# A change to a kernel

A Trainium2 kernel in raw Bass. Each change is traced through the code before it is run; then its result is given, and at the end why.

## The inputs

The reference program's inputs, by name, type and shape:

~~~text
x: float32 [64, 64, 128]
ctx_1024: float32 [64, 64, 128]
L0_xattn_Wq: float32 [64, 64]
L0_xattn_bq: float32 [64]
L0_xattn_Wk: float32 [64, 64]
L0_xattn_bk: float32 [64]
L0_xattn_Wv: float32 [64, 64]
L0_xattn_bv: float32 [64]
L0_xattn_Wo: float32 [64, 64]
L0_xattn_bo: float32 [64]
L0_ffn_Wq: float32 [128, 128]
L0_ffn_Wk: float32 [128, 128]
L0_ffn_Wv: float32 [128, 128]
L0_ffn_Wo: float32 [128, 128]
L0_ffn_Wff: float32 [128, 128]
L1_xattn_Wq: float32 [128, 128]
L1_xattn_bq: float32 [128]
L1_xattn_Wk: float32 [128, 128]
L1_xattn_bk: float32 [128]
L1_xattn_Wv: float32 [128, 128]
L1_xattn_bv: float32 [128]
L1_xattn_Wo: float32 [128, 128]
L1_xattn_bo: float32 [128]
L1_ffn_gate_w: float32 [8, 128]
L1_ffn_w1: float32 [8, 128, 352]
L1_ffn_w2: float32 [8, 352, 128]
L1_ffn_w3: float32 [8, 128, 352]
L2_xattn_Wq: float32 [128, 512]
L2_xattn_Wk: float32 [128, 512]
L2_xattn_Wv: float32 [128, 512]
L2_xattn_Wo: float32 [512, 128]
L2_xattn_bo: float32 [128]
L2_ffn_Wr: float32 [128, 8]
L2_ffn_br: float32 [8]
L2_ffn_W1: float32 [8, 128, 512]
L2_ffn_b1: float32 [8, 512]
L2_ffn_W2: float32 [8, 512, 128]
L2_ffn_b2: float32 [8, 128]
L3_xattn_Wq1: float32 [128, 128]
L3_xattn_Wk1: float32 [128, 128]
L3_xattn_Wv1: float32 [128, 128]
L3_xattn_Wq2: float32 [128, 128]
L3_xattn_Wk2: float32 [128, 128]
L3_xattn_Wv2: float32 [128, 128]
L3_xattn_fc1_w: float32 [128, 128]
L3_xattn_fc1_b: float32 [128]
L3_xattn_fc2_w: float32 [128, 128]
L3_xattn_fc2_b: float32 [128]
L3_xattn_ln1_g: float32 [128]
L3_xattn_ln1_b: float32 [128]
L3_xattn_ln2_g: float32 [128]
L3_xattn_ln2_b: float32 [128]
L3_xattn_ln3_g: float32 [128]
L3_xattn_ln3_b: float32 [128]
L3_ffn_W_r: float32 [128, 128]
L3_ffn_W_k: float32 [128, 128]
L3_ffn_W_v: float32 [128, 128]
L3_ffn_mu_r: float32 [128]
L3_ffn_mu_k: float32 [128]
~~~

## The kernel

This version passes the check below. Parts that the changes do not touch are left out, as marked.

~~~python
from contextlib import ExitStack
import numpy as np
import concourse.bass as bass
from concourse import mybir
F32 = mybir.dt.float32
BF16 = mybir.dt.bfloat16
U32 = mybir.dt.uint32
I32 = mybir.dt.int32
ALU = mybir.AluOpType
ACT = mybir.ActivationFunctionType
AX = mybir.AxisListType.X
P = 128
B, T, D = 64, 64, 128
NT = B // 2
NTOK = B * T
E = 8
# ... lines 17 to 20 left out
CHUNK = 256
# ... lines 22 to 29 left out
def pipeline(eng, n, steps, straight=False, period=2):
# ... lines 31 to 35 left out
        for lag, fn in steps:
# ... lines 37 to 47 left out
def done(eng, sem, u, per=1):
    eng.wait_ge(sem, per * u + per)
def free(eng, sem, u, bufs=2, per=1):
    if isinstance(u, int) and u < bufs:
        return
    eng.wait_ge(sem, per * u + (per - per * bufs))
def landed(eng, sems, u, p):
    eng.wait_ge(sems[p], 8 * u + (16 - 8 * p))
def pack_layout():
    cols = {}
    at = 0
    for name, n in PACK:
        cols[name] = (at, n)
        at += n
    return cols, at
PACK = [
    ("ident", 128), ("mask4", 4), ("minus12", 4), ("ones4", 128), ("maskB", 8), ("cos", 128), ("sin", 128),
    ("a0_wq", 128), ("a0_wqr", 128), ("a0_wk", 128), ("a0_wkr", 128), ("a0_wv", 128), ("a0_wo", 128),
# ... lines 66 to 72 stand in the diff
    ("a2_wq", 512), ("a2_wk", 512), ("a2_wv", 512), ("a2_wo", 512), ("a2_bo", 128),
    ("f2_wr", 8), ("f2_br", 8),
    ("a3_wq1", 128), ("a3_wk1", 128), ("a3_wv1", 128), ("a3_wq2", 128), ("a3_wk2", 128),
    ("a3_wv2", 128), ("a3_fc1", 128), ("a3_fc2", 128), ("a3_b1", 1), ("a3_b2", 128),
    ("a3_g1", 128), ("a3_c1", 128), ("a3_g2", 128), ("a3_c2", 128), ("a3_g3", 128), ("a3_c3", 128),
    ("f3_wr", 128), ("f3_wk", 128), ("f3_wv", 128), ("f3_mr", 1), ("f3_mk", 1),
]
COLS, PACKW = pack_layout()
FIRST = COLS["ones"][0]
IN_FLIGHT = 4
HEADS = 16
GH = 8
class Net:
# ... lines 86 to 88 left out
    def w(self, name, lo=0, hi=None):
        at, n = COLS[name]
        return self.W[:, at + lo:at + (n if hi is None else hi)]
def opener(net, ctx, stage):
    nc = net.nc
    net.stale, net.current = net.current, []
    def sb(name, shape, dt=F32):
        return ctx.enter_context(nc.sbuf_tensor(f"{stage}_{name}", shape, dt))
    def ps(name, shape, dt=F32):
        return ctx.enter_context(nc.psum_tensor(f"{stage}_{name}", shape, dt))
    def sem(name):
        net.current.append(ctx.enter_context(nc.semaphore(f"{stage}_{name}")))
        return net.current[-1]
    return sb, ps, sem
def clear_stale(net, sp):
    for sem in net.stale:
        sp.sem_clear(sem)
class Bank:
    def __init__(self, n, uses):
        self.n, self.uses, self.order = n, uses, list(uses)
    def take(self, pe, name, u):
        at = self.order.index(name)
        lag = self.uses[name][0]
        before = [(m, u + lag - self.uses[m][0] - (k >= at)) for k, m in enumerate(self.order)]
# ... lines 113 to 119 left out
    def reader_done(self, pe, m, u):
        _, sem, per, nth = self.uses[m]
        pe.wait_ge(sem, per * u + nth)
class LayerNorm:
    def __init__(self, net, sb, sem, xn, xn_used, ready=None):
        self.net, self.xn, self.xn_used = net, xn, xn_used
# ... lines 126 to 129 left out
        self.half = sb("ln_half", [P, 2])
        self.s_half = sem("ln_half")
# ... lines 132 to 135 left out
        self.s_xn = sem("xn")
    def setup(self, pool):
        self.net.nc.gpsimd.memset(self.half[:, 0:1], -0.5).then_inc(self.s_half, 1)
        self.net.nc.gpsimd.memset(self.half[:, 1:2], LN_EPS).then_inc(self.s_half, 1)
        pool.wait_ge(self.s_half, 2)
    def vector_stats(self, dve, u, p):
        nc = self.net.nc
        if self.ready:
            done(dve, self.ready, u)
        free(dve, self.s_moments, u)
        if not isinstance(u, int):
            self.moments_waits(dve, u - 1)
        nc.vector.bn_stats(self.stats[:, p, :], self.net.X[:, u, :]).then_inc(self.s_stats, 1)
# ... lines 149 to 152 left out
    def vector_moments(self, dve, u, p):
        if isinstance(u, int):
            self.moments_waits(dve, u)
        self.net.nc.vector.bn_aggr(self.moments[:, p, :], self.stats[:, p, :]).then_inc(self.s_moments, 1)
    def pool_rstd(self, pool, u, p):
        nc = self.net.nc
        done(pool, self.s_moments, u)
        free(pool, self.s_xn, u)
        nc.gpsimd.tensor_tensor(self.rstd[:, p, 0:1], self.moments[:, p, 1:2], self.half[:, 1:2],
                                ALU.add).then_inc(self.s_vareps, 1)
        done(pool, self.s_vareps, u)
        nc.gpsimd.tensor_tensor(self.rstd[:, p, 1:2], self.rstd[:, p, 0:1], self.half[:, 0:1],
                                ALU.pow).then_inc(self.s_rstd, 1)
    def vector_apply(self, dve, u, p):
        done(dve, self.s_moments, u)
        done(dve, self.s_rstd, u)
        free(dve, self.xn_used, u)
        self.net.nc.vector.tensor_scalar(self.xn[:, p, :], self.net.X[:, u, :], self.moments[:, p, 0:1],
                                         self.rstd[:, p, 1:2], ALU.subtract, ALU.mult
                                         ).then_inc(self.s_xn, 1)
def load_stage(net):
    nc = net.nc
    with ExitStack() as ctx:
        _, _, sem = opener(net, ctx, "load")
        s_first, s_zero = sem("weights"), sem("zero")
# ... lines 178 to 197 left out
def attention0_stage(net):
    nc, X, w = net.nc, net.X, net.w
    SCALE = 8 ** -0.5
    SG, HG, DEEP = 4, 4, 8
    with ExitStack() as ctx:
        sb, ps, sem = opener(net, ctx, "a0")
        xn = sb("xn", [P, 2, D])
# ... lines 205 to 211 left out
        V = sb("V", [P, 2, SG, 160])
        PT = sb("PT", [P, 2, SG, HG, D])
        mx = sb("mx", [P, 2, SG, HG])
# ... lines 215 to 220 left out
        rden = sb("rden", [P, D])
        zT = sb("zT", [P, 2, D])
        S = ps("S", [P, 2, 512])
# ... lines 224 to 227 left out
        pY = ps("pY", [P, 512])
# ... lines 229 to 233 left out
        s_proj, s_v, s_vs = sem("proj"), sem("v"), sem("v_out")
        s_cos, s_sin, s_rot, s_qk, s_msk = sem("cos"), sem("sin"), sem("rot"), sem("qk"), sem("masked")
        s_S, s_mx, s_split = sem("scores"), sem("max"), sem("split")
        s_mt, s_mts, s_ST, s_exp = sem("max_t"), sem("max_t_out"), sem("scores_t"), sem("exp")
        s_o, s_rd, s_zn, s_y, s_x = sem("o"), sem("rden"), sem("zn"), sem("y"), sem("x")
        ln = LayerNorm(net, sb, sem, xn, s_proj)
# ... lines 240 to 244 left out
                def fn(u, p):
                    free(sp, reader, u)
                    sp.dma_start(tile[:, p % 2, :], net.dram["ctx"][2 * u:2 * u + 2] if isinstance(u, int)
                                 else net.dram["ctx"][bass.ds(2 * u, 2)]).then_inc(sems[p % 2], 16)
# ... lines 249 to 294 left out
            nc.vector.tensor_copy(identb[:, :], w("ident")).then_inc(s_tb, 1)
# ... lines 296 to 308 left out
                def fn(u, p):
                    dve.wait_ge(s_S, 2 * u + half + 1)
                    free(dve, s_split, u, per=5)
                    nc.vector.tensor_reduce(mx[:, p % 2, 2 * half:2 * half + 2],
                                            S[:, :, :].rearrange("p g (h k) -> p g h k", k=D), AX, ALU.max
                                            ).then_inc(s_mx, 1)
# ... lines 315 to 331 left out
        def _(act):
# ... lines 333 to 337 left out
            def spread(u, p):
                done(act, s_qk, u)
                free(act, s_ST, u, bufs=DEEP, per=2)
                for j in range(HG):
                    i = nc.scalar.activation(qkM[:, p, :, j, :], qk[:, p], ACT.Copy,
                                             scale=w("mask4")[:, j:j + 1])
                i.then_inc(s_msk, 1)
            def exps(nth):
                def fn(u, p):
                    half = 1 - nth
                    act.wait_ge(s_ST, 2 * u + nth + 1)
                    free(act, s_o, u)
                    nc.scalar.activation(PT[:, p % 2, 2 * half:2 * half + 2].rearrange("p g h k -> p g (h k)"),
                                         ST[:, :, :], ACT.Exp, scale=SCALE).then_inc(s_exp, 1)
                return fn
            def take_v(u, p):
                done(act, s_v, u)
                free(act, s_o, u)
                dst = V[:, p % 2].rearrange("p g (h c) -> p g h c", c=40)[:, :, :, 0:8]
# ... lines 357 to 361 left out
        def _(pe):
# ... lines 363 to 367 left out
            def project(u, p):
# ... lines 369 to 375 left out
                nc.tensor.matmul(pQ[:, 3, :], w("a0_wkr"), cK[:, q, :], start=True, stop=True
                                 ).then_inc(s_proj, 1)
            def scores(half):
                def fn(u, p):
                    done(pe, s_msk, u)
                    if not (isinstance(u, int) and 2 * u + half == 0):
                        pe.wait_ge(s_mx, 2 * u + half)
                    for b in range(2):
                        r = slice(64 * half + 32 * b, 64 * half + 32 * b + 32)
                        i = nc.tensor.matmul(S[:, b, :], qk[r, p, 0, :],
                                             qkM[r, p, 1].rearrange("p h k -> p (h k)"),
                                             start=True, stop=True)
                    i.then_inc(s_S, 1)
                return fn
# ... lines 390 to 393 left out
            def scores_t(nth):
                def fn(u, p):
                    half = 1 - nth
                    if not (isinstance(u, int) and 2 * u + nth == 0):
                        pe.wait_ge(s_exp, 2 * u + nth)
                    for b in range(2):
                        at = 64 * half + 32 * b
# ... lines 401 to 405 left out
                    for j in range(HG):
                        for b in range(2):
                            at = 64 * half + 32 * b
# ... lines 409 to 413 left out
            def values(u, p):
# ... lines 415 to 417 left out
                nc.tensor.matmul(pV, cV[:, p % 2, :], w("a0_wv"), start=True, stop=True).then_inc(s_v, 1)
            def product_v(u, p):
                done(pe, s_exp, u, per=2)
                done(pe, s_vs, u)
                free(pe, s_zn, u, bufs=1)
                q = p % 2
                ones4 = w("ones4").rearrange("p (h c) -> p h c", h=HG)
                for n in range(2):
                    for j in range(HG):
                        for g in range(SG):
                            r = slice(32 * g, 32 * g + 32)
                            i = nc.tensor.matmul(pO[r, D * n:D * n + D], ones4[:, j, :] if n else V[:, q, g, 32 * j:32 * j + 32],
                                                 PT[:, q, g, j, :], start=j == 0, stop=j == HG - 1)
                i.then_inc(s_o, 1)
            def output(u, p):
                done(pe, s_zn, u)
                free(pe, s_x, u, bufs=1)
                nc.tensor.matmul(pY[:, 0:D], w("a0_wo"), zT[:, p % 2, :], start=True, stop=True
                                 ).then_inc(s_y, 1)
            pipeline(pe, NT, [(6, scores(0)), (9, scores_t(0)), (8, transpose_max), (10, product_v),
                              (6, scores(1)), (9, scores_t(1)), (11, output), (8, values), (3, project)],
                     period=DEEP)
# ... lines 440 to 469 stand in the diff
        def _(sp):
            clear_stale(net, sp)
# ... lines 472 to 618 stand in the diff
    with ExitStack() as ctx:
        sb, ps, sem = opener(net, ctx, "n0")
        sq = sb("squares", [P, PART, D])
        root = sb("root", [P, 2, NT])
        inv = sb("inv", [P, 2, NT])
        s_sq, s_ss, s_rt, s_v, s_m, s_g, s_x = [sem(n) for n in (
            "squares", "sums", "root", "factor", "scaled", "gelu", "x")]
# ... lines 626 to 632 left out
        def _(pool):
            for k in range(4):
                pool.wait_ge(s_ss, k)
                nc.gpsimd.tensor_tensor(sq[:, :, :], part(Y, k), part(Y, k), ALU.mult).then_inc(s_sq, 1)
        @block.vector
        def _(dve):
            for k in range(4):
                dve.wait_ge(s_sq, k + 1)
# ... lines 641 to 643 left out
            nc.vector.tensor_scalar(root[:, 0], root[:, 0], L2_EPS, None, ALU.max).then_inc(s_v, 1)
            dve.wait_ge(s_v, 1)
            nc.vector.reciprocal(inv[:, 0], root[:, 0]).then_inc(s_v, 1)
            dve.wait_ge(s_v, 2)
            nc.vector.tensor_tensor(root[:, 1], root[:, 1], inv[:, 0], ALU.mult).then_inc(s_v, 1)
            dve.wait_ge(s_v, 3)
            nc.vector.tensor_scalar(root[:, 1], root[:, 1], L2_EPS, None, ALU.max).then_inc(s_v, 1)
            dve.wait_ge(s_v, 4)
            nc.vector.reciprocal(inv[:, 1], root[:, 1]).then_inc(s_v, 1)
            dve.wait_ge(s_v, 5)
            nc.vector.tensor_tensor(inv[:, 0], inv[:, 0], inv[:, 1], ALU.mult).then_inc(s_v, 1)
            dve.wait_ge(s_v, 6)
            for k in range(4):
                f = inv[:, 0, PART * k:PART * k + PART].unsqueeze(2).broadcast_to([P, PART, D])
                nc.vector.tensor_tensor(part(Y, k), part(Y, k), f, ALU.mult).then_inc(s_m, 1)
            for k in range(4):
                dve.wait_ge(s_g, k + 1)
                nc.vector.tensor_tensor(part(X, k), part(X, k), part(Y, k), ALU.add).then_inc(s_x, 1)
        @block.scalar
        def _(act):
            act.wait_ge(s_ss, 4)
            nc.scalar.activation(root[:, :, :], net.norms[:, :, :], ACT.Sqrt).then_inc(s_rt, 1)
            for k in range(4):
                act.wait_ge(s_m, k + 1)
                nc.scalar.activation(part(Y, k), part(Y, k), ACT.Gelu).then_inc(s_g, 1)
def attention1_stage(net):
    nc, X, w = net.nc, net.X, net.w
    SCALE = 8 ** -0.5
    with ExitStack() as ctx:
        sb, ps, sem = opener(net, ctx, "a1")
        xn = sb("xn", [P, 2, D])
        xT = sb("xT", [P, 2, P])
        cK = sb("cK", [P, 2, P])
        cV = sb("cV", [P, 2, P])
        blk = sb("blk", [P, 2, 2, P])
        spread = sb("spread", [P, 2, 2, GH, T])
        Pr = sb("Pr", [P, 2, 2, GH * T])
        mx = sb("mx", [P, 2, 2, GH])
        V = sb("V", [P, 2, 2, 8, 2, 9])
        PT = sb("PT", [P, 2, 8, P])
        zn = sb("zn", [P, 2, D])
        zT = sb("zT", [P, 2, P])
        rden = sb("rden", [P, 2, HEADS, 1])
        allow = sb("allow", [P, T], BF16)
        identb = sb("identb", [P, P], BF16)
        S = ps("S", [P, 2, 512])
        PTp = ps("PTp", [P, 2, 512])
        pXY, pA, pVZ, pO = [ps(n, [P, 512]) for n in ("pXY", "pA", "pVZ", "pO")]
        pX, pY, pV, pZ = pXY[:, 0:128], pXY[:, 128:256], pVZ[:, 0:128], pVZ[:, 128:256]
        s_ones, s_zero, s_tb = sem("ones"), sem("zero"), sem("tables")
        s_cK = [sem("cK_even"), sem("cK_odd")]
        s_cV = [sem("cV_even"), sem("cV_odd")]
        s_xt, s_xts, s_proj = sem("xt"), sem("xt_out"), sem("proj")
        s_blk, s_spread = sem("blk"), sem("spread")
        s_S, s_mx, s_sub, s_exp = sem("scores"), sem("max"), sem("sub"), sem("exp")
        s_pt, s_pts, s_v, s_vs = sem("pt"), sem("pt_out"), sem("v"), sem("v_out")
        s_o, s_rd, s_zn, s_zt, s_zts = sem("o"), sem("rden"), sem("zn"), sem("zt"), sem("zt_out")
        s_y, s_add, s_x = sem("y"), sem("added"), sem("x")
        ln = LayerNorm(net, sb, sem, xn, s_xt)
        block = ctx.enter_context(nc.Block())
        @block.sync
        def _(sp):
            clear_stale(net, sp)
            def load_for(tile, sems, reader):
                def fn(u, p):
                    free(sp, reader, u)
                    sp.dma_start(tile[:, p, :], net.dram["ctxT"][u]).then_inc(sems[p], 16)
# ... lines 711 to 723 left out
        def _(dve):
            mask = w("maskB").unsqueeze(2).broadcast_to([P, GH, T])
            nc.vector.tensor_copy(allow[:, :], w("allow1")).then_inc(s_tb, 1)
            nc.vector.tensor_copy(identb[:, :], w("ident")).then_inc(s_tb, 1)
            def take_spread(u, p):
                done(dve, s_blk, u)
                free(dve, s_S, u, per=2)
                for g in range(2):
                    src = pA[:, 384 + T * g:384 + T * g + T].unsqueeze(1).broadcast_to([P, GH, T])
                    i = nc.vector.scalar_tensor_tensor(spread[:, p, g], src, w("a1_bk")[:, g:g + 1],
                                                       mask, ALU.add, ALU.mult)
                i.then_inc(s_spread, 1)
            def softmax(g):
                def fn(u, p):
                    Sg = S[:, g, :].rearrange("p (h k) -> p h k", k=T)
                    dve.wait_ge(s_S, 2 * u + g + 1)
                    nc.vector.tensor_reduce(mx[:, p, g, :], Sg, AX, ALU.max).then_inc(s_mx, 1)
                    dve.wait_ge(s_mx, 2 * u + g + 1)
                    free(dve, s_pt, u, per=2)
                    nc.vector.tensor_tensor(Pr[:, p, g, :].rearrange("p (h k) -> p h k", k=T), Sg,
                                            mx[:, p, g, :].unsqueeze(2).broadcast_to([P, GH, T]),
                                            ALU.subtract).then_inc(s_sub, 1)
                return fn
# ... lines 747 to 772 left out
            def take_blk(u, p):
                done(act, s_proj, u)
                free(act, s_S, u, per=2)
                for b in range(2):
                    r = slice(64 * b, 64 * b + 64)
                    for g in range(2):
                        i = nc.scalar.activation(blk[r, p, g, 64 * b:64 * b + 64],
                                                 pA[r, 256 + T * g:256 + T * g + T], ACT.Identity,
                                                 bias=w("a1_bq")[r, g:g + 1])
                i.then_inc(s_blk, 1)
            def exps(g):
                def fn(u, p):
                    act.wait_ge(s_sub, 2 * u + g + 1)
                    nc.scalar.activation(Pr[:, p, g, :], Pr[:, p, g, :], ACT.Exp, scale=SCALE
                                         ).then_inc(s_exp, 1)
# ... lines 788 to 798 left out
                def fn(u, p):
                    free(act, s_o, u)
                    act.wait_ge(s_pt, 2 * u + g + 1)
                    nc.scalar.activation(PT[:, p, 4 * g:4 * g + 4].rearrange("p j q -> p (j q)"),
                                         PTp[:, g, :], ACT.Copy).then_inc(s_pts, 1)
# ... lines 804 to 817 left out
                nc.tensor.transpose(pX, xn[:, p, :], w("ident")).then_inc(s_xt, 1)
# ... lines 819 to 844 left out
                def fn(u, p):
                    pe.wait_ge(s_exp, 2 * u + g + 1)
                    if not (isinstance(u, int) and u == 0):
                        pe.wait_ge(s_pts, 2 * u + (g - 1))
                    for j in range(4):
                        i = nc.tensor.transpose(PTp[:, g, P * j:P * j + P],
                                                Pr[:, p, g, P * j:P * j + P], w("ident"))
                    i.then_inc(s_pt, 1)
# ... lines 853 to 881 left out
                nc.tensor.transpose(pZ, zn[:, p, :], w("ident")).then_inc(s_zt, 1)
# ... lines 883 to 892 left out
    SCALE = 64 ** -0.5
    with ExitStack() as ctx:
        sb, ps, sem = opener(net, ctx, "a2")
        xn = sb("xn", [P, 2, D])
        xT = sb("xT", [P, 2, P])
# ... lines 898 to 901 left out
        V = sb("V", [P, 2, 2, 4, 2, 65])
        Pr = sb("Pr", [P, 2, 512])
        PT = sb("PT", [P, 2, 4, P])
        mx = sb("mx", [P, 2, 8])
        rden = sb("rden", [P, 2, 2, 4, 1])
        zn = sb("zn", [P, 2, 512])
        zT = sb("zT", [P, 2, 4, P])
        S, pQ, pK, pV, pT, pZ = [ps(n, [P, 512]) for n in ("S", "pQ", "pK", "pV", "pT", "pZ")]
        pO = ps("pO", [P, 2, 512])
        s_ones, s_zero = sem("ones"), sem("zero")
        s_cK = [sem("cK_even"), sem("cK_odd")]
        s_cV = [sem("cV_even"), sem("cV_odd")]
        s_xt, s_xts, s_q, s_qs, s_k, s_ks = [sem(n) for n in ("xt", "xt_out", "q", "q_out", "k", "k_out")]
        s_v, s_vs, s_S, s_mx, s_sub, s_exp = [sem(n) for n in ("v", "v_out", "scores", "max", "sub", "exp")]
        s_pt, s_pts, s_o, s_rd, s_zn = [sem(n) for n in ("pt", "pt_out", "o", "rden", "zn")]
        s_zt, s_zts, s_y, s_add, s_x = [sem(n) for n in ("zt", "zt_out", "y", "bias_added", "x")]
        combine = Combine(net, net.routing, sem)
        ln = LayerNorm(net, sb, sem, xn, s_xt, combine.s_x)
# ... lines 920 to 924 left out
                def fn(u, p):
                    free(sp, reader, u)
                    sp.dma_start(tile[:, p, :], net.dram["ctxT"][u]).then_inc(sems[p], 16)
# ... lines 928 to 951 left out
            def softmax(u, p):
                Sh = S[:, :].rearrange("p (h k) -> p h k", k=T)
                done(dve, s_S, u)
                nc.vector.tensor_reduce(mx[:, p, :], Sh, AX, ALU.max).then_inc(s_mx, 1)
                done(dve, s_mx, u)
                free(dve, s_pt, u)
                nc.vector.tensor_tensor(Pr[:, p, :].rearrange("p (h k) -> p h k", k=T), Sh,
                                        mx[:, p, :].unsqueeze(2).broadcast_to([P, 8, T]),
                                        ALU.subtract).then_inc(s_sub, 1)
# ... lines 961 to 1020 left out
                nc.tensor.transpose(pQ[:, 0:128], xn[:, p, :], w("ident")).then_inc(s_xt, 1)
# ... lines 1022 to 1044 left out
            def scores(u, p):
                done(pe, s_qs, u)
                done(pe, s_ks, u)
                free(pe, s_sub, u, bufs=1)
                for b in range(2):
                    r = slice(64 * b, 64 * b + 64)
                    for j in range(4):
                        i = nc.tensor.matmul(S[r, P * j:P * j + P], q[:, p, j, r], k[:, p, j, :, r],
                                             start=True, stop=True)
                i.then_inc(s_S, 1)
# ... lines 1055 to 1058 left out
                    i = nc.tensor.transpose(pT[:, P * j:P * j + P], Pr[:, p, P * j:P * j + P], w("ident"))
# ... lines 1060 to 1075 left out
                    i = nc.tensor.transpose(pZ[:, P * j:P * j + P], zn[:, p, P * j:P * j + P], w("ident"))
# ... lines 1077 to 1090 left out
    def __init__(self, net, sb, sem, name, used=None):
        self.net, self.used = net, used
# ... lines 1093 to 1095 left out
        self.half = sb(name + "_half", [P, 2])
        self.spare = sb(name + "_spare", [1, 1])
        self.s_half, self.s_stats, self.s_spare = sem(name + "_half"), sem(name + "_stats"), sem(name + "_sp")
# ... lines 1099 to 1115 left out
    def pool_rstd(self, pool, u, p):
        nc = self.net.nc
        done(pool, self.s_moments, u)
        nc.gpsimd.tensor_tensor(self.rstd[:, p, :, 0:1], self.moments[:, p, :, 1:2],
                                self.half[:, 1:2].unsqueeze(1).broadcast_to([P, 2, 1]), ALU.add
                                ).then_inc(self.s_vareps, 1)
        done(pool, self.s_vareps, u)
        nc.gpsimd.tensor_tensor(self.rstd[:, p, :, 1:2], self.rstd[:, p, :, 0:1],
                                self.half[:, 0:1].unsqueeze(1).broadcast_to([P, 2, 1]), ALU.pow
                                ).then_inc(self.s_rstd, 1)
    def vector_apply(self, dve, u, p, src, dsts):
        done(dve, self.s_moments, u)
        done(dve, self.s_rstd, u)
        if self.used is not None:
            free(dve, self.used, u)
        for t in range(2):
            for dst in dsts(t):
                i = self.net.nc.vector.tensor_scalar(dst, src(t), self.moments[:, p, t, 0:1],
                                                     self.rstd[:, p, t, 1:2], ALU.subtract, ALU.mult)
        i.then_inc(self.s_out, 1)
# ... lines 1136 to 1145 left out
    nc, X, Y, R, w = net.nc, net.X, net.Y, net.R, net.w
    SCALE = 8 ** -0.5
    i2 = "2" if cross else "1"
    with ExitStack() as ctx:
        sb, ps, sem = opener(net, ctx, "c3" if cross else "s3")
        xs = sb("xs", [P, 2, 2, D])
        xT = sb("xT", [P, 2, 2 * P])
        cT = sb("cT", [P, 2, 2, P]) if cross else None
        qk = sb("qk", [P, 2, 2, 2 * P])
        V = sb("V", [P, NT, D + 1])
# ... lines 1156 to 1159 left out
        mx = sb("mx", [P, 2, 2])
        Pr = sb("Pr", [P, 2, 2, P])
        PT = sb("PT", [P, 2, 2, P])
        rden = sb("rden", [P, 2, 2, 1])
        y = sb("y", [P, 2, 2, D])
        pX, pQ, pV, pS = [ps(n, [P, 512]) for n in ("pX", "pQ", "pV", "pS")]
        pL, pT, pO = [ps(n, [P, 512]) for n in ("pL", "pT", "pO")]
        s_zero, s_ones = sem("zero"), sem("ones")
        s_xs, s_xt, s_xts, s_qk, s_qks, s_v, s_vs = [sem(n) for n in (
            "xs", "xt", "xt_out", "qk", "qk_out", "v", "v_out")]
        s_S, s_Se, s_nz, s_L, s_len, s_pad, s_e1, s_e2, s_mx, s_sub, s_exp = [sem(n) for n in (
            "scores", "scores_out", "nonzero", "first_row", "lengths", "pad", "masked", "masked2",
            "max", "sub", "exp")]
        s_pt, s_pts, s_o, s_rd, s_y, s_g, s_b = [sem(n) for n in (
            "pt", "pt_out", "o", "rden", "y", "gain", "bias")]
# ... lines 1175 to 1317 left out
                    i = nc.tensor.transpose(pX[:, P * t:P * t + P], xs[:, p, t], w("ident"))
# ... lines 1319 to 1335 left out
            def scores(u, p):
                done(pe, s_qks, u)
                free(pe, s_Se, u, bufs=1)
                for t in range(2):
                    for b in range(2):
                        c = slice(P * t + T * b, P * t + T * b + T)
                        i = nc.tensor.matmul(pS[T * b:T * b + T, T * t:T * t + T], qk[:, p, 0, c],
                                             qk[:, p, 1, c], start=True, stop=True)
                i.then_inc(s_S, 1)
# ... lines 1345 to 1353 left out
                    i = nc.tensor.transpose(pT[:, P * t:P * t + P], Pr[:, p, t], w("ident"))
                i.then_inc(s_pt, 1)
            def product_v(u, p):
                done(pe, s_pts, u)
                done(pe, s_vs, u)
                free(pe, s_y, u, bufs=1)
                for t in range(2):
                    i = nc.tensor.matmul(pO[:, (D + 1) * t:(D + 1) * (t + 1)], PT[:, p, t], tile_of(V, u, t),
                                         start=True, stop=True)
                i.then_inc(s_o, 1)
# ... lines 1364 to 1366 left out
    nc, X, Y, w = net.nc, net.X, net.Y, net.w
    xs, xT, h, y = sb("xs", [P, 2, 2, D]), sb("xT", [P, 2, 2 * P]), sb("h", [P, 2, 2 * P]), sb("y", [P, 2, 2, D])
    pX, pH, pO = ps("pX", [P, 512]), ps("pH", [P, 512]), ps("pO", [P, 512])
    s_xs, s_xt, s_xts, s_h, s_hs, s_o, s_y1, s_y, s_g, s_b, s_x = [sem(n) for n in (
        "xs", "xt", "xt_out", "h", "h_out", "o", "y1", "y", "gain", "bias", "x")]
# ... lines 1372 to 1413 left out
                i = nc.tensor.transpose(pX[:, P * t:P * t + P], xs[:, p, t], w("ident"))
# ... lines 1415 to 1432 left out
    xT = sb("xT", [P, 2, 4, T + 1])
# ... lines 1434 to 1437 left out
    pX, pR, pK, pW = [ps(n, [P, 512]) for n in ("pX", "pR", "pK", "pW")]
    s_mu, s_zero, s_xt, s_xts, s_part, s_mix, s_r, s_rs, s_k, s_k1, s_k2, s_w, s_o, s_x = [
        sem(n) for n in ("mu", "zero", "xt", "xt_out", "part", "mix", "r", "r_out", "k", "k1", "k2",
                         "w", "o", "x")]
# ... lines 1442 to 1500 left out
                i = nc.tensor.transpose(pX[:, P * t:P * t + P], xs[:, p, t], w("ident"))
# ... lines 1502 to 1526 left out
        sb, ps, sem = opener(net, ctx, "m3")
# ... lines 1528 to 1550 left out
class Routing:
    def __init__(self, net, first):
        nc, ctx = net.nc, net.ctx
        name = "r1" if first else "r2"
        def sb(n, shape, dt=F32):
            return ctx.enter_context(nc.sbuf_tensor(f"{name}_{n}", shape, dt))
# ... lines 1557 to 1565 left out
    nc, X, R, w = net.nc, net.X, net.R, net.w
    with ExitStack() as ctx:
        sb, ps, sem = opener(net, ctx, "g1" if rt.first else "g2")
        xn, xT = sb("xn", [P, 2, 2, D]), sb("xT", [P, 2, 2 * P])
        pX, pL = ps("pX", [P, 512]), ps("pL", [P, 512])
# ... lines 1571 to 1623 left out
def route_stage(net, rt):
# ... lines 1625 to 1628 left out
    with ExitStack() as ctx:
        sb, ps, sem = opener(net, ctx, "t1" if first else "t2")
        L = rt.logits
# ... lines 1632 to 1774 left out
def experts_stage(net, rt):
# ... lines 1776 to 1784 left out
    NSL = CHUNK // P
# ... lines 1786 to 1914 left out
class Combine:
# ... lines 1916 to 1945 left out
    def add(self, pool, u):
        net = self.net
        self.arrive(pool, u)
        x, rows = net.X[:, u, :], (net.Y[:, u, :], net.R[:, u, :])
# ... lines 1950 to 1982 left out
def build(nc, dram):
    with ExitStack() as ctx:
        W = ctx.enter_context(nc.sbuf_tensor("W", [P, PACKW], F32))
        X = ctx.enter_context(nc.sbuf_tensor("X", [P, NT, D], F32))
# ... lines 1987 to 1990 left out
        net.Y = ctx.enter_context(nc.sbuf_tensor("Y", [P, NT, D], F32))
        net.R = ctx.enter_context(nc.sbuf_tensor("R", [P, NT, D], F32))
        net.norms = ctx.enter_context(nc.sbuf_tensor("norms", [P, 2, NT], F32))
# ... lines 1994 to 2028 left out
def lay_out(inp):
    c = constants()
    def bd(w):
        z = np.zeros((P, P), np.float32)
# ... lines 2033 to 2035 left out
    def rows(v):
        return np.broadcast_to(v[None, :], (P, v.size))
    def col(v):
        return v.reshape(-1, 1)
    turn = np.arange(64).reshape(8, 8)[:, [2, 3, 0, 1, 4, 5, 6, 7]].reshape(-1)
    g = {k: np.asarray(v) for k, v in inp.items()}
    wq, wk = g["L0_xattn_Wq"], g["L0_xattn_Wk"]
    c["a0_wq"], c["a0_wqr"] = bd(wq.T), bd(wq[turn].T)
    c["a0_wk"], c["a0_wkr"] = bd(wk.T), bd(wk[turn].T)
    c["a0_wv"], c["a0_wo"] = bd(g["L0_xattn_Wv"].T), bd(g["L0_xattn_Wo"].T)
    b = [g["L0_xattn_bq"], g["L0_xattn_bq"][turn], g["L0_xattn_bk"], g["L0_xattn_bk"][turn],
# ... lines 2047 to 2054 stand in the diff
    for n, m in (("a1_bq", "bq"), ("a1_bk", "bk")):
        v = g["L1_xattn_" + m].reshape(2, 64).T
        c[n] = np.concatenate([v, v], 0)
    c["a1_bv"], c["a1_bo"] = col(g["L1_xattn_bv"]), rows(g["L1_xattn_bo"])
    c["f1_gate"] = g["L1_ffn_gate_w"].T
    c["a2_wq"], c["a2_wk"], c["a2_wv"] = g["L2_xattn_Wq"], g["L2_xattn_Wk"], g["L2_xattn_Wv"]
    c["a2_wo"] = g["L2_xattn_Wo"].reshape(4, P, D).transpose(1, 0, 2).reshape(P, 512)
    c["a2_bo"] = rows(g["L2_xattn_bo"])
    c["f2_wr"], c["f2_br"] = g["L2_ffn_Wr"], rows(g["L2_ffn_br"])
# ... lines 2064 to 2066 left out
    c["a3_b1"], c["a3_b2"] = col(g["L3_xattn_fc1_b"]), rows(g["L3_xattn_fc2_b"])
    for i in "123":
        c["a3_g" + i], c["a3_c" + i] = rows(g[f"L3_xattn_ln{i}_g"]), rows(g[f"L3_xattn_ln{i}_b"])
    c["f3_wr"], c["f3_wk"], c["f3_wv"] = g["L3_ffn_W_r"].T, g["L3_ffn_W_k"].T, g["L3_ffn_W_v"].T
    c["f3_mr"], c["f3_mk"] = col(g["L3_ffn_mu_r"]), col(g["L3_ffn_mu_k"])
    wpack = np.ascontiguousarray(np.concatenate([c[n] for n, _ in PACK], 1))
# ... lines 2073 to 2089 left out
def kernel(**inputs):
# ... lines 2091 to 2094 left out
    dram = {n[3:-5]: nc.dram_tensor(n, a.shape, mybir.dt.from_np(a.dtype), kind="ExternalInput").ap()
            for n, a in arrays.items()}
    dram["out"] = nc.dram_tensor("out_0_dram", (B, T, D), F32, kind="ExternalOutput").ap()
    dram["slots_in"] = nc.dram_tensor("slots_in", (2 * NTOK * TOPK, D), F32).ap()
    dram["slots_out"] = nc.dram_tensor("slots_out", (NCH1 * CHUNK, D), F32).ap()
# ... lines 2100 to 2102 left out
~~~

## The check

Each version is built for the chip and then run in the instruction-level simulator with its race detector on. The run must end, and the outputs must be finite and agree with the reference within bounds. A version can fail by a data race, a semaphore race, a deadlock, NaN or inf, wrong values, a read of memory that it has not written, or a refusal by the build. The simulator fills memory that was never written with NaN and refuses most reads of bytes that still belong to an earlier tile. The race detector takes semaphore waits and drains, with what follows from them, as order. Queue order serves between TensorE's matmuls and transposes, except in the row-tile case below; on another engine it does not order a compute instruction's write after an earlier compute instruction's read, whatever the distance. It also counts as data races, when nothing orders them, two engines on one PSUM bank and 32-partition quadrant, reads included; two matmuls from different row tiles of one tiling mode into one bank and quadrant; and two Pool instructions in which different Q7 cores both read or both write the same 16 partitions, the cores being counted from each operand's start partition. A wait on an engine's compute instruction covers its earlier compute instructions. Most reads of SBUF or PSUM bytes last written under another tensor's name are refused, padding included.

## Change 1, to the kernel above

~~~diff
--- before.py
+++ after.py
@@ -66,7 +66,7 @@
     ("a0_bias", 6),
     ("ones", 128), ("tri", 128), ("sel0", 128), ("iota64", 64), ("causal", 64), ("allow1", 64),
     ("rank8", 8), ("iota8", 8), ("chunk0", NCH1), ("spare", TOPK * NT),
-    ("f0_wq", 128), ("f0_wk", 128), ("f0_wv", 128), ("f0_woT2", 256), ("f0_wo2", 256), ("f0_wff", 128),
+    ("f0_wq", 128), ("f0_wk", 128), ("f0_wv", 128), ("f0_woT", 128), ("f0_wo", 128), ("f0_wff", 128),
     ("a1_wq", 128), ("a1_wk", 128), ("a1_wv", 128), ("a1_wo", 128), ("a1_bq", 2), ("a1_bk", 2),
     ("a1_bv", 1), ("a1_bo", 128),
     ("f1_gate", 8),
@@ -440,30 +440,33 @@
 def key_attention0_stage(net):
     nc, X, w = net.nc, net.X, net.w
     SCALE = D ** -0.5
-    RUN = P + 8
+    SG, HG, RING = 4, 4, 6
     with ExitStack() as ctx:
         sb, ps, sem = opener(net, ctx, "f0")
         xn = sb("xn", [P, 2, D])
         xT = sb("xT", [P, 2, P])
-        blk = sb("blk", [P, 2, 2, P])
-        spread = sb("spread", [P, 2, 2, GH, T])
-        Pr = sb("Pr", [P, 2, HEADS, T])
+        qkv = sb("qkv", [P, RING, 3, P])
+        spread = sb("spread", [P, 2, 2, HG, T])
+        Pr = sb("Pr", [P, 3, HEADS, T])
         mx = sb("mx", [P, 2, HEADS])
+        part2 = sb("part2", [P, 2, HEADS, 32])
+        part4 = sb("part4", [P, 2, HEADS, 16])
         sums = sb("sums", [P, 2, HEADS])
-        rden = sb("rden", [P, 2, 2, GH, 1])
-        vsp = sb("vsp", [P, 2, 2, GH * RUN])
-        zT = sb("zT", [P, 2, 2, P])
-        wow = sb("wow", [P, 2, 2 * D])
+        rden = sb("rden", [P, 2, HEADS, 1])
+        V = sb("V", [P, 2, SG, 160])
+        zT = sb("zT", [P, 2, P])
+        wow = sb("wow", [P, 2 * D])
         junk = sb("junk", [P, D])
-        vraw = net.R
-        S = ps("S", [P, 2, 1024])
-        pX, pA, pZ, pY = [ps(n, [P, 512]) for n in ("pX", "pA", "pZ", "pY")]
+        S = ps("S", [P, 2, 2, 512])
+        pA = ps("pA", [P, 512])
+        pZ = ps("pZ", [P, 2, 512])
+        pY = ps("pY", [P, 512])
         s_zero = sem("zero")
-        s_xt, s_xts, s_proj, s_v = sem("xt"), sem("xt_out"), sem("proj"), sem("v")
-        s_blk, s_spread = sem("blk"), sem("spread")
+        s_xt, s_xts, s_proj, s_qkv = sem("xt"), sem("xt_out"), sem("proj"), sem("qkv")
+        s_spread, s_half, s_quart = sem("spread"), sem("half_sums"), sem("quarter_sums")
         s_S, s_mx, s_sub, s_exp, s_sum = sem("scores"), sem("max"), sem("sub"), sem("exp"), sem("sum")
         s_rd, s_vs, s_z, s_zt, s_y = sem("rden"), sem("v_out"), sem("z"), sem("zt"), sem("y")
-        s_w, s_sq, s_wz, s_wzs = sem("w_out"), sem("squares"), sem("wowff"), sem("wowff_out")
+        s_sq, s_wz, s_wzs = sem("squares"), sem("wowff"), sem("wowff_out")
         ln = LayerNorm(net, sb, sem, xn, s_xt)
         block = ctx.enter_context(nc.Block())
         @block.sync
@@ -472,147 +475,129 @@
         @block.gpsimd
         def _(pool):
             ln.setup(pool)
-            for t in (blk, vsp, zT):
-                nc.gpsimd.memset(t[:], 0.0).then_inc(s_zero, 1)
-            pipeline(pool, NT, [(1, lambda u, p: ln.pool_rstd(pool, u, p))])
+            nc.gpsimd.memset(V[:], 0.0).then_inc(s_zero, 1)
+            mask = w("mask4").unsqueeze(2).broadcast_to([P, HG, T])
+            def spread_q(u, p):
+                done(pool, s_qkv, u)
+                free(pool, s_S, u)
+                for b in range(2):
+                    src = qkv[:, u % RING, 0, T * b:T * b + T].unsqueeze(1).broadcast_to([P, HG, T])
+                    i = nc.gpsimd.tensor_tensor(spread[:, p, b], src, mask, ALU.mult)
+                i.then_inc(s_spread, 1)
+            def add_up(u, p):
+                done(pool, s_exp, u)
+                free(pool, s_quart, u)
+                nc.gpsimd.tensor_tensor(part2[:, p], Pr[:, u % 3, :, 0:32], Pr[:, u % 3, :, 32:64], ALU.add
+                                        ).then_inc(s_half, 1)
+                done(pool, s_half, u)
+                free(pool, s_sum, u)
+                nc.gpsimd.tensor_tensor(part4[:, p], part2[:, p, :, 0:16], part2[:, p, :, 16:32], ALU.add
+                                        ).then_inc(s_quart, 1)
+            pipeline(pool, NT, [(6, add_up), (1, lambda u, p: ln.pool_rstd(pool, u, p)), (4, spread_q)],
+                     straight=True)
         @block.vector
         def _(dve):
-            mask = w("maskB").unsqueeze(2).broadcast_to([P, GH, T])
-            def take_spread(u, p):
-                done(dve, s_v, u)
-                free(dve, s_S, u, per=2)
-                for g in range(2):
-                    src = pA[:, 384 + T * g:384 + T * g + T].unsqueeze(1).broadcast_to([P, GH, T])
-                    i = nc.vector.tensor_tensor(spread[:, p, g], src, mask, ALU.mult)
-                i.then_inc(s_spread, 1)
-            def softmax(g):
-                def fn(u, p):
-                    hs = slice(GH * g, GH * g + GH)
-                    Sg = S[:, p, 512 * g:512 * g + 512].rearrange("p (h k) -> p h k", k=T)
-                    dve.wait_ge(s_S, 2 * u + g + 1)
-                    nc.vector.tensor_reduce(mx[:, p, hs], Sg, AX, ALU.max).then_inc(s_mx, 1)
-                    dve.wait_ge(s_mx, 2 * u + g + 1)
-                    free(dve, s_z, u)
-                    nc.vector.tensor_tensor(Pr[:, p, hs], Sg,
-                                            mx[:, p, hs].unsqueeze(2).broadcast_to([P, GH, T]),
-                                            ALU.subtract).then_inc(s_sub, 1)
-                return fn
+            def softmax(u, p):
+                Sg = S[:, p].rearrange("p r (h k) -> p (r h) k", k=T)
+                done(dve, s_S, u)
+                nc.vector.tensor_reduce(mx[:, p], Sg, AX, ALU.max).then_inc(s_mx, 1)
+                done(dve, s_mx, u)
+                free(dve, s_z, u, bufs=3)
+                free(dve, s_half, u, bufs=3)
+                nc.vector.tensor_tensor(Pr[:, u % 3], Sg, mx[:, p].unsqueeze(2).broadcast_to([P, HEADS, T]),
+                                        ALU.subtract).then_inc(s_sub, 1)
             def divide_v(u, p):
-                done(dve, s_exp, u)
-                nc.vector.tensor_reduce(sums[:, p, :], Pr[:, p], AX, ALU.add).then_inc(s_sum, 1)
+                done(dve, s_quart, u)
+                free(dve, s_rd, u)
+                nc.vector.tensor_reduce(sums[:, p, :], part4[:, p], AX, ALU.add).then_inc(s_sum, 1)
                 done(dve, s_sum, u)
                 free(dve, s_vs, u)
-                nc.vector.reciprocal(rden[:, p].rearrange("p g h c -> p (g h c)"), sums[:, p, :]
-                                     ).then_inc(s_rd, 1)
+                nc.vector.reciprocal(rden[:, p, :, 0], sums[:, p, :]).then_inc(s_rd, 1)
                 done(dve, s_rd, u)
                 free(dve, s_z, u)
-                for b in range(2):
-                    r = slice(64 * b, 64 * b + 64)
-                    out = vsp[r, p].rearrange("p g (h x) -> p g h x", x=RUN)[:, :, :, 64 * b:64 * b + 8]
-                    i = nc.vector.tensor_tensor(
-                        out, vraw[r, u, :].rearrange("p (g h c) -> p g h c", g=2, c=8),
-                        rden[r, p].broadcast_to([64, 2, GH, 8]), ALU.mult)
-                i.then_inc(s_vs, 1)
-            def keep_w(u, p):
-                done(dve, s_y, u)
-                nc.vector.tensor_copy(net.Y[:, u, :], pY[:, 128:256]).then_inc(s_w, 1)
-            dve.wait_ge(s_zero, 3)
+                dst = V[:, p].rearrange("p g (h c) -> p g h c", c=40)[:, :, :, 0:8]
+                nc.vector.tensor_tensor(dst, qkv[:, u % RING, 2].rearrange("p (g h c) -> p g h c", g=SG, h=HG),
+                                        rden[:, p].rearrange("p (g h) c -> p g h c", g=SG).broadcast_to([P, SG, HG, 8]),
+                                        ALU.mult).then_inc(s_vs, 1)
+            dve.wait_ge(s_zero, 1)
             dve.wait_ge(s_wz, 1)
-            nc.vector.tensor_copy(wow[:, :, D:2 * D], pA[:, 0:2 * D].rearrange("p (g d) -> p g d", g=2)
-                                  ).then_inc(s_wzs, 1)
-            nc.vector.tensor_copy(wow[:, :, 0:D], w("f0_wo2").rearrange("p (g d) -> p g d", g=2)
-                                  ).then_inc(s_wzs, 1)
-            pipeline(dve, NT, [(4, take_spread), (9, keep_w),
-                               (2, lambda u, p: ln.vector_apply(dve, u, p)),
-                               (0, lambda u, p: ln.vector_stats(dve, u, p)),
-                               (1, lambda u, p: ln.vector_moments(dve, u, p)), (6, divide_v),
-                               (5, softmax(0)), (5, softmax(1))])
+            nc.vector.tensor_copy(wow[:, D:2 * D], pA[:, 0:D]).then_inc(s_wzs, 1)
+            nc.vector.tensor_copy(wow[:, 0:D], w("f0_wo")).then_inc(s_wzs, 1)
+            pipeline(dve, NT, [(2, lambda u, p: ln.vector_apply(dve, u, p)), (5, softmax),
+                               (1, lambda u, p: ln.vector_moments(dve, u, p)),
+                               (0, lambda u, p: ln.vector_stats(dve, u, p)), (7, divide_v)], straight=True)
         @block.scalar
         def _(act):
-            act.wait_ge(s_zero, 3)
             def take_xt(u, p):
                 done(act, s_xt, u)
                 free(act, s_proj, u)
-                nc.scalar.activation(xT[:, p, :], pX[:, 0:128], ACT.Copy).then_inc(s_xts, 1)
-            def take_blk(u, p):
+                nc.scalar.activation(xT[:, p, :], pA[:, 384:512], ACT.Copy).then_inc(s_xts, 1)
+            def take_qkv(u, p):
                 done(act, s_proj, u)
-                free(act, s_S, u, per=2)
-                for b in range(2):
-                    r = slice(64 * b, 64 * b + 64)
-                    i = nc.scalar.activation(blk[r, p, :, 64 * b:64 * b + 64],
-                                             pA[r, 256:384].rearrange("p (g t) -> p g t", t=T), ACT.Copy)
-                i.then_inc(s_blk, 1)
-                nc.scalar.activation(vraw[:, u, :], pA[:, 128:256], ACT.Copy).then_inc(s_v, 1)
+                free(act, s_S, u, bufs=RING)
+                free(act, s_vs, u, bufs=RING)
+                nc.scalar.activation(qkv[:, u % RING].rearrange("p a t -> p (a t)"), pA[:, 0:384], ACT.Copy
+                                     ).then_inc(s_qkv, 1)
             def exps(u, p):
-                done(act, s_sub, u, per=2)
-                nc.scalar.activation(Pr[:, p], Pr[:, p], ACT.Exp, scale=SCALE).then_inc(s_exp, 1)
+                done(act, s_sub, u)
+                nc.scalar.activation(Pr[:, u % 3], Pr[:, u % 3], ACT.Exp, scale=SCALE).then_inc(s_exp, 1)
             def take_z(u, p):
                 done(act, s_z, u)
                 free(act, s_y, u)
-                for b in range(2):
-                    r = slice(64 * b, 64 * b + 64)
-                    i = nc.scalar.activation(zT[r, p, :, 64 * b:64 * b + 64],
-                                             pZ[r, 0:128].rearrange("p (g t) -> p g t", t=T), ACT.Copy)
-                i.then_inc(s_zt, 1)
+                nc.scalar.activation(zT[:, p].rearrange("p (b t) -> p b t", b=2), pZ[:, :, 0:T], ACT.Copy
+                                     ).then_inc(s_zt, 1)
             def squares(u, p):
-                done(act, s_w, u)
-                nc.scalar.activation(junk[:, :], pY[:, 0:128], ACT.Square,
-                                     accum_out=net.norms[:, 0, u:u + 1] if isinstance(u, int)
-                                     else net.norms[:, 0, bass.ds(u, 1)]).then_inc(s_sq, 1)
-            pipeline(act, NT, [(9, squares), (7, take_z), (3, take_blk), (5, exps), (2, take_xt)])
+                done(act, s_y, u)
+                nc.scalar.activation(junk[:, :], pY[:, 0:D], ACT.Square,
+                                     accum_out=net.norms[:, 0, u:u + 1]).then_inc(s_sq, 1)
+                nc.scalar.activation(net.Y[:, u, :], pY[:, D:2 * D], ACT.Copy).then_inc(s_sq, 1)
+            pipeline(act, NT, [(3, take_qkv), (9, squares), (5, exps), (2, take_xt), (8, take_z)],
+                     straight=True)
         @block.tensor
         def _(pe):
-            for g in range(2):
-                i = nc.tensor.matmul(pA[:, D * g:D * g + D], w("f0_woT2", D * g, D * g + D), w("f0_wff"),
-                                     start=True, stop=True)
-            i.then_inc(s_wz, 1)
+            nc.tensor.matmul(pA[:, 0:D], w("f0_woT"), w("f0_wff"), start=True, stop=True).then_inc(s_wz, 1)
             def transpose_x(u, p):
                 done(pe, ln.s_xn, u)
                 free(pe, s_xts, u, bufs=1)
-                nc.tensor.transpose(pX[:, 0:128], xn[:, p, :], w("ident")).then_inc(s_xt, 1)
+                free(pe, s_qkv, u, bufs=1)
+                nc.tensor.transpose(pA[:, 384:512], xn[:, p, :], w("ident")).then_inc(s_xt, 1)
             def project(u, p):
                 done(pe, s_xts, u)
-                free(pe, s_spread, u, bufs=1)
-                nc.tensor.matmul(pA[:, 128:256], xT[:, p, :], w("f0_wv"), start=True, stop=True)
-                for b in range(2):
-                    r = slice(64 * b, 64 * b + 64)
-                    for g in range(2):
-                        c = slice(64 * g, 64 * g + 64)
-                        nc.tensor.matmul(pA[r, 256 + T * g:256 + T * g + T], w("f0_wk")[:, c],
-                                         xT[:, p, r], start=True, stop=True)
-                        i = nc.tensor.matmul(pA[r, 384 + T * g:384 + T * g + T], w("f0_wq")[:, c],
-                                             xT[:, p, r], start=True, stop=True)
-                i.then_inc(s_proj, 1)
-            def scores(g):
-                def fn(u, p):
-                    done(pe, s_spread, u)
-                    done(pe, s_blk, u)
-                    free(pe, s_sub, u, per=2)
-                    nc.tensor.matmul(S[:, p, 512 * g:512 * g + 512], blk[:, p, g, :],
-                                     spread[:, p, g].rearrange("p h t -> p (h t)"),
-                                     start=True, stop=True).then_inc(s_S, 1)
-                return fn
-            def product_v(g):
-                def fn(u, p):
-                    if g == 0:
-                        done(pe, s_vs, u)
-                        free(pe, s_zt, u, bufs=1)
-                    for h in range(GH):
-                        i = nc.tensor.matmul(pZ[:, T * g:T * g + T], vsp[:, p, g, P * h:P * h + P],
-                                             Pr[:, p, GH * g + h, :], start=h == 0, stop=h == GH - 1)
-                    if g == 1:
-                        i.then_inc(s_z, 1)
-                return fn
+                free(pe, s_qkv, u, bufs=1)
+                nc.tensor.matmul(pA[:, 0:128], w("f0_wq"), xT[:, p, :], start=True, stop=True)
+                nc.tensor.matmul(pA[:, 128:256], w("f0_wk"), xT[:, p, :], start=True, stop=True)
+                nc.tensor.matmul(pA[:, 256:384], xT[:, p, :], w("f0_wv"), start=True, stop=True
+                                 ).then_inc(s_proj, 1)
+            def scores(u, p):
+                done(pe, s_spread, u)
+                free(pe, s_sub, u)
+                for half in range(2):
+                    for b in range(2):
+                        for r in range(2):
+                            at = 64 * r + 32 * half
+                            rows = slice(at, at + 32)
+                            i = nc.tensor.matmul(S[64 * b:64 * b + 64, p, r, 256 * half:256 * half + 256],
+                                                 qkv[rows, u % RING, 1, T * b:T * b + T],
+                                                 spread[rows, p, b].rearrange("p h t -> p (h t)"),
+                                                 start=True, stop=True)
+                i.then_inc(s_S, 1)
+            def product_v(u, p):
+                done(pe, s_vs, u)
+                free(pe, s_zt, u, bufs=1)
+                for j in range(HG):
+                    for g in range(SG):
+                        for b in range(2):
+                            rows = slice(64 * b, 64 * b + 64)
+                            i = nc.tensor.matmul(pZ[32 * g:32 * g + 32, b, 0:T], V[rows, p, g, 32 * j:32 * j + 32],
+                                                 Pr[rows, u % 3, HG * g + j, :], start=j == 0, stop=j == HG - 1)
+                i.then_inc(s_z, 1)
             def output(u, p):
                 done(pe, s_zt, u)
-                free(pe, s_sq, u, bufs=1)
-                for g in range(2):
-                    i = nc.tensor.matmul(pY[:, 0:256], zT[:, p, g, :], wow[:, g, :],
-                                         start=g == 0, stop=g == 1)
-                i.then_inc(s_y, 1)
+                free(pe, s_sq, u, bufs=1, per=2)
+                nc.tensor.matmul(pY[:, 0:256], zT[:, p, :], wow[:, :], start=True, stop=True).then_inc(s_y, 1)
             pe.wait_ge(s_wzs, 2)
-            pipeline(pe, NT, [(5, scores(0)), (5, scores(1)), (9, output), (7, product_v(0)),
-                              (7, product_v(1)), (3, project), (2, transpose_x)])
+            pipeline(pe, NT, [(3, project), (9, output), (5, scores), (2, transpose_x), (8, product_v)],
+                     straight=True)
 def norm_gelu_stage(net):
     nc, X, Y = net.nc, net.X, net.Y
     PART = NT // 4
@@ -2047,8 +2032,7 @@
          g["L0_xattn_bv"], g["L0_xattn_bo"]]
     c["a0_bias"] = np.stack([np.concatenate([v, v]) for v in b], 1)
     c["f0_wq"], c["f0_wk"], c["f0_wv"] = g["L0_ffn_Wq"], g["L0_ffn_Wk"], g["L0_ffn_Wv"]
-    groups = [np.concatenate([g["L0_ffn_Wo"][64 * n:64 * n + 64]] * 2, 0) for n in range(2)]
-    c["f0_wo2"], c["f0_woT2"] = np.concatenate(groups, 1), np.concatenate([m.T for m in groups], 1)
+    c["f0_wo"], c["f0_woT"] = g["L0_ffn_Wo"], g["L0_ffn_Wo"].T
     c["f0_wff"] = g["L0_ffn_Wff"]
     for n, m in (("a1_wq", "Wq"), ("a1_wk", "Wk"), ("a1_wv", "Wv"), ("a1_wo", "Wo")):
         c[n] = g["L1_xattn_" + m].T
~~~

### Trace

1. Hunks in order.
- `PACK`: `f0_woT2`/`f0_wo2` (256 columns each) become `f0_woT`/`f0_wo` (128 each).
- Buffers: `blk`, `vsp`, `vraw` go. `qkv` (ring of 6), `part2`, `part4` and `V` come. `Pr` has 3 slots. `S` is `[P, 2, 2, 512]`, `pZ` `[P, 2, 512]`; `pX` is folded into `pA`.
- Semaphores: `s_qkv`, `s_half`, `s_quart` new; `s_v`, `s_blk`, `s_w` gone.
- Pool: `spread_q`, `add_up` added. Vector: one `softmax`, new `divide_v`. Scalar: `take_qkv`, `take_z`, `squares` changed. Tensor: every step rewritten.
- `lay_out`: `f0_wo`, `f0_woT` supplied.

2. Space. `S` is 2·2·2048 = 8192 bytes per partition, four banks. `pA` is one, `pZ` two, `pY` one: eight banks, exactly 16 KiB. In SBUF, `qkv` 9216, `Pr` 12288, `part2` 4096, `part4` 2048, `V` 5120, `spread` 4096, while `vsp` (17408), `blk` (2048) and half of `spread` leave. The pack shrinks by 1 KiB. There is no large growth.

3. `pA`, shared by transpose, projections and Scalar reads. At tick t, `project(t-3)` comes before `transpose_x(t-2)`. The latter has `free(pe, s_qkv, u, bufs=1)`, which waits for `s_qkv` ≥ t-2, so `take_qkv(t-3)` has read the bank. `project(u)` has `done(pe, s_xts, u)`, so `take_xt(u)` has read columns 384:512. At the start, Vector reads `pA[:, 0:D]`, and `pe.wait_ge(s_wzs, 2)` holds the pipeline. Both engines' uses of the bank alternate under waits.

4. Scores layout. Group 2r+half sits on rows 64r+32·half and lands in `S[..., p, r, 256*half...]`. `"p r (h k) -> p (r h) k"` gives head 8r+4half+h = 4(2r+half)+h, which agrees with `HG * g + j` in `product_v`. The values are right if `mask4` picks eight rows within 32; its making is left out, but `attention0_stage` uses it the same way for heads.

5. Row tiles in `scores`. Do two of the eight matmuls share a bank and quadrant from different row tiles? For u=0, p=0, in order (half, b, r):
 - 0,0,0: rows 0-31, partitions 0-63, bank (0,0), columns 0-255.
 - 0,0,1: rows 64-95, partitions 0-63, bank (0,1).
 - 0,1,0: rows 0-31, partitions 64-127, bank (0,0).
 - 0,1,1: rows 64-95, partitions 64-127, bank (0,1).
 - 1,0,0: rows 32-63, partitions 0-63, bank (0,0), columns 256-511.
 - 1,0,1: rows 96-127, partitions 0-63, bank (0,1).
 - 1,1,0 and 1,1,1: the same with partitions 64-127.

 The first and fifth have row tiles at 0 and 32, K=32 and M=64 alike, thus one tiling mode, and they write bank (0,0), quadrants 0 and 1. Columns differ, but the conflict is counted by bank and quadrant.

6. Does anything order the first against the fifth? The waits are `done(pe, s_spread, u)` and `free(pe, s_sub, u)`, both before the loop. Inside `for half in range(2):` there is no wait, and only the last matmul increments `s_S`. Three matmuls in between are on rows 0 and 64, still not on row 32's tile. The Trainium skill's PSUM page says different row tiles cannot access one bank at the same time, that software must synchronise them, and that two TensorE writes from different row tiles of one mode into one bank and quadrant raised the collision error. Queue order does not serve across row tiles under the check. By contrast `attention0_stage` has `pe.wait_ge(s_mx, 2 * u + half)` ahead of each half, so rows 0 and 64 into its bank 0 are separated by a Vector read. Here the pair stays unordered, on every trip: u=15 uses banks (1,r), u=31 the same.

7. `product_v`. Row tile 64b writes `pZ[32g..., b, 0:T]`, bank b. Row tile 0 meets only bank 0, row tile 64 only bank 1. The groups over j are interleaved, but each lies in its own bank and quadrant, so `start=j == 0` clears no other group's bits. `V` is fully zeroed by the memset before `dve.wait_ge(s_zero, 1)`; head j at 40j is seen at offset 8j in slice 32j. Sound.

8. Rings. `Pr[:, u % 3]` is rewritten under `free(dve, s_z, u, bufs=3)` and `free(dve, s_half, u, bufs=3)`, covering the Tensor and Pool readers of u-3. `qkv` slot u%6 waits for `s_S` and `s_vs` of u-6; `s_S` also implies that `spread_q(u-6)` ended. `mx[p]`: `scores(u)` waits for `s_sub` of u-2 and `softmax(u)` waits for `s_S`, so the old read is over. `sums` has `free(dve, s_rd, u)`, `part2` `s_quart`, `part4` `s_sum`. No open access in these.

9. Deadlock. The tightest wait is `softmax(t-5)` on `product_v(t-8)`, the last Tensor step of the same tick. Before it stand `transpose_x(t-2)`, fed by `vector_apply(t-2)` which precedes `softmax` on Vector, and `scores(t-5)`, needing `s_sub` of t-7. `product_v(t-8)` needs `divide_v(t-8)` from tick t-1 and `take_z(t-9)` from tick t-1. `output(t-9)` needs that same `take_z`. `exps(t-5)` follows `squares(t-9)`, whose `s_y` comes earlier in the tick. No cycle. `squares` adds 2 per trip to `s_sq`, matching `per=2`.

10. Operands. Pool touches only SBUF, and each operand begins at partition 0, so each core stays on its own 16. Vector reads one PSUM tensor in `softmax`. `take_z` reads two banks of `pZ` after `done(act, s_z, u)`. Nothing illegal appears.

11. Weighing. Only step 6 stays open, and it holds on every schedule from the first trip: row tile 32 writes bank (0,0), quadrants 0 and 1, unordered against row tile 0. The values would probably be right apart from it, and no hang precedes it. The forecast is a data race reported in `scores` of the changed stage. Remaining doubt lies in how the detector treats the intervening matmuls.

Verdict before the run: it fails with a data race (chance of passing: 14 in 100).

### Result

The version failed with a data race.

~~~text
PsumBankConflict: PSUM bank conflict (core 0): PE WRITE(f0_S) and the earlier PE WRITE(f0_S) both use PSUM bank 0, partitions 0-31, and nothing orders them: the earlier instruction is PE instruction #2031 and engine PE is only synchronized with PE instructions through #2027. PSUM collision: two Tensor Engine matmuls from different row tiles (stationary operands at SBUF partitions 0 and 32, tiling mode 32x64) write the same PSUM bank quadrant (partitions 0-63 and 0-63) without ordering. The PE array runs different row tiles of one tiling mode concurrently; on trn2 this is NRT error 1004 (PSUM_COLLISION) at 4 or more fp32 columns per matmul and silently wrong sums at 1-2 columns.
Prior Instruction I-6959 :  PE Matmult wait:S[f0_spread]>=1 out=[dt.float32@f0_S_set:[[2048, 64], [1, 256]]] in=[dt.float32@f0_spread_set:[[1024, 32], [1, 256]], dt.float32@f0_qkv_set+128:[[2304, 32], [1, 64]]] start_tensor_calc=True stop_tensor_calc=True tile_size=(32, 64) tile_position=(0, 0) 
Current Instruction I-6963 :  PE Matmult out=[dt.float32@f0_S_set+256:[[2048, 64], [1, 256]]] in=[dt.float32@f0_spread_set+32768:[[1024, 32], [1, 256]], dt.float32@f0_qkv_set+73856:[[2304, 32], [1, 64]]] start_tensor_calc=True stop_tensor_calc=True tile_size=(32, 64) tile_position=(32, 0) 
~~~

## Trying a fix

Steps 5 and 6 found it: #2031 (I-6963, rows 32) follows #2027's I-6959 (rows 0) into `f0_S` bank 0 unordered. In this layout each bank takes both halves, so one repair is to make the Tensor queue wait for half 0's completion. `product_v` already separates its row tiles by bank.

~~~diff
--- before.py
+++ after.py
@@ -465,4 +465,5 @@
         s_xt, s_xts, s_proj, s_qkv = sem("xt"), sem("xt_out"), sem("proj"), sem("qkv")
         s_spread, s_half, s_quart = sem("spread"), sem("half_sums"), sem("quarter_sums")
+        s_S0 = sem("first_scores")
         s_S, s_mx, s_sub, s_exp, s_sum = sem("scores"), sem("max"), sem("sub"), sem("exp"), sem("sum")
         s_rd, s_vs, s_z, s_zt, s_y = sem("rden"), sem("v_out"), sem("z"), sem("zt"), sem("y")
@@ -573,4 +574,7 @@
                 free(pe, s_sub, u)
                 for half in range(2):
+                    if half == 1:
+                        i.then_inc(s_S0, 1)
+                        done(pe, s_S0, u)
                     for b in range(2):
                         for r in range(2):
~~~

The fourth matmul's increment, once waited for, covers all of half 0, so rows 32 and 96 enter the two banks after rows 0 and 64. `s_S` keeps one increment per trip, so its other waits stay right. The wait depends only on matmuls already issued, so it adds no deadlock. The cost is one semaphore. A second fault behind the first, in the rewritten rings or values, is the main risk; steps 7 to 9 hold. Chance of passing: 86 in 100.

The patched version passed the check.

The pass confirms that waiting for half 0 orders the row tiles; it was not run on a chip. The patch cures the fault and gives up overlap between the halves, so "The cost is one semaphore" is incomplete. In "#2031 (I-6963, rows 32) follows #2027's I-6959 (rows 0)" the numbers are misplaced: #2031 is the earlier instruction, I-6959, and #2027 is only how far the queue is synchronized.

## Why change 1 failed

The deciding rule is in the message and in the Trainium skill's PSUM page: different row tiles of one tiling mode must not write one bank and quadrant unordered, whatever the columns. These matmuls write 256 columns each, so the fault is one of the chip too. Before the change, `blk[:, p, g, :]` took all 128 rows for each score matmul, so there was one row tile, and each g had its own bank.

The trace in hindsight. The forecast was right. Step 6 decided it, on step 5's list: its first and fifth matmuls are the two that the message prints.

Step 6 is right that the three matmuls in between are on rows 0 and 64: in order they are on rows 64, 0 and 64. Step 5's "one tiling mode" is confirmed by the printed (32, 64).

Step 9's conclusion of no cycle is supported by the patched version, which keeps the wait of `softmax(t-5)` on `product_v(t-8)`. Its added wait in `scores` is for matmuls issued earlier on the same queue.

The result settles step 11's doubt: the intervening matmuls give no order. Step 4 leaned on the left-out making of `mask4`; the values agree in the patched version. Step 7's row-tile and accumulation claims hold there too.

To carry over. When a matmul is split into row tiles, list for each its stationary start partition, bank and quadrants, and look for a wait between any two of one tiling mode that differ in row tile but share a bank and quadrant; disjoint columns do not help.
